# A change to a kernel

A Trainium2 kernel in Tile for eight cores. Each change is traced through the code before it is run; then its result is given, and at the end why.

## The inputs

From the reference program:

~~~python
kernel_name = 'mk_conv_seq_d2_conv_nhwc512_r4_9a4b52'
~~~

The reference program's inputs, by name, type and shape, before any split over the cores:

~~~text
x: bfloat16 [8, 56, 56, 128]
L0_conv_mlp_h1_w: bfloat16 [896, 448]
L0_conv_mlp_w1_w: bfloat16 [896, 448]
L0_conv_mlp_c_w: bfloat16 [128, 128]
L0_conv_reweight_h_w: bfloat16 [128, 128]
L0_conv_reweight_w_w: bfloat16 [128, 128]
L0_conv_param_h: bfloat16 [1, 448]
L0_conv_param_w: bfloat16 [1, 448]
L1_conv_wq: bfloat16 [128, 128]
L1_conv_bq: bfloat16 [128]
L1_conv_wk: bfloat16 [128, 128]
L1_conv_bk: bfloat16 [128]
L1_conv_wv: bfloat16 [128, 128]
L1_conv_bv: bfloat16 [128]
L1_conv_wo: bfloat16 [128, 128]
L1_conv_bo: bfloat16 [128]
L1_conv_ln_gamma: bfloat16 [128]
L1_conv_ln_beta: bfloat16 [128]
L1_conv_spatial_bias: bfloat16 [59, 59]
~~~

## The kernel

This version passes the check below. Lines that stand in the diff are not repeated here, as marked.

~~~python
import numpy as np
import ml_dtypes
import concourse.bass as bass
import concourse.tile as tile
from concourse import mybir
from contextlib import ExitStack
BF = mybir.dt.bfloat16
F16 = mybir.dt.float16
F32 = mybir.dt.float32
ACTF = mybir.ActivationFunctionType
ALU = mybir.AluOpType
PSUM = bass.MemoryType.PSUM
ENG = mybir.EngineType
H = 56
W = 56
C = 128
NG = 8
NF = 112
TOK = H * W
QC = 448
NCHUNK = TOK // QC
def input_shard_spec():
    return {"x": (("core_a", "core_b", "hbm"), None, None, None)}
def _constants():
    t = np.arange(448)
    ke = np.arange(226, 449, 2)
    ko = np.arange(225, 449, 2)
    cst = np.zeros((512, 4, NF), np.float64)
    for grp, ks in ((0, ke), (2, ko)):
        ang = 2 * np.pi * ((np.outer(t, ks)) % 896) / 896.0
        cst[:448, grp, :] = np.cos(ang)
        cst[:448, grp + 1, :] = -np.sin(ang)
    cst = cst.reshape(4, 128, 4, NF).transpose(1, 0, 2, 3)
    n = np.arange(448)
    dst = np.zeros((NF, 4, 448), np.float64)
    for grp, ks in ((0, ke), (2, ko)):
        ang = 2 * np.pi * ((np.outer(ks, 2 * n)) % 896) / 896.0
        wgt = np.where(ks == 448, 0.5, 1.0)[:, None]
        dst[:, grp, :] = -wgt * np.cos(ang)
        dst[:, grp + 1, :] = wgt * np.sin(ang)
    sel = np.zeros((128, 2, 56), np.float64)
    for hh in range(2):
        for w in range(56):
            sel[hh * 64 + w, hh, w] = 1.0
    b16 = ml_dtypes.bfloat16
    fold = np.concatenate([sel[:, 0] + sel[:, 1], sel[:, 0] - sel[:, 1]], axis=1)
    ident = np.concatenate([sel[:, 0], sel[:, 1]], axis=1)
    eye = np.eye(128)
# ... lines 49 to 55 stand in the diff
        small.astype(b16),
    )
NT = ((0, 128), (128, 96), (224, 128), (352, 96))
def kernel(tc, ins, outs):
    nc = tc.nc
    with ExitStack() as st:
        _body(tc, nc, ins, outs[0], st)
def _body(tc, nc, ins, out, st):
    cst_np, dst_np, small_np = _constants()
    cst_d = nc.inline_tensor(cst_np, name="dft_fwd")
    dst_d = nc.inline_tensor(dst_np, name="dft_inv")
    small_d = nc.inline_tensor(small_np, name="sel_small")
    x = ins["x"]
    xt = x.tensor if isinstance(x, bass.AP) else x
    x_off = x.offset if isinstance(x, bass.AP) else 0
    def xap(off, dims):
# ... lines 72 to 82 stand in the diff
    vH = keep.tile([128, 2, 8, 32], BF, name="vH")
    x1T = keep.tile([128, TOK], BF, name="x1T")
    x1k = keep.tile([128, TOK], BF, name="x1k")
    EA = keep.tile([128, 104, 88], BF, name="EA")
    EB = keep.tile([128, 104, 56], BF, name="EB")
    EH = keep.tile([128, 56, 56], BF, name="EH")
    woP = keep.tile([128, 2, 128], BF, name="woP")
    gam = keep.tile([112, 128], BF, name="gam")
    bet = keep.tile([112, 128], BF, name="bet")
# ... lines 92 to 100 stand in the diff
    l0w = pro.enter_context(tc.tile_pool(name="l0w", bufs=2))
    ps = pro.enter_context(tc.tile_pool(name="psp", bufs=8, space=PSUM))
# ... lines 103 to 115 stand in the diff
    sb = ins["L1_conv_spatial_bias"]
    nc.sync.dma_start(out=X[0][0:64], in_=xap(0, [[C, 64], [RS, 28], [1, C]]))
    nc.scalar.dma_start(out=X[0][64:120], in_=xap(28 * RS, [[C, 56], [RS, 28], [1, C]]))
    nc.gpsimd.dma_start(out=X[0][120:128], in_=xap(0, [[C, 8], [RS, 28], [1, C]]))
    nc.gpsimd.dma_start(out=small[:], in_=small_d[:, :])
    nc.sync.dma_start(
        out=frow[:, 0:59], in_=sb[:, 0:1].rearrange("a b -> b a"), allow_slow_non_contiguous=True
    )
    nc.sync.dma_start(out=X[1][0:56], in_=xap(0, [[RS, 56], [C, 28], [1, C]]))
    nc.scalar.dma_start(out=X[1][64:120], in_=xap(28 * C, [[RS, 56], [C, 28], [1, C]]))
    nc.gpsimd.dma_start(out=X[1][56:64], in_=xap(0, [[RS, 8], [C, 28], [1, C]]))
    nc.gpsimd.dma_start(out=X[1][120:128], in_=xap(0, [[RS, 8], [C, 28], [1, C]]))
    nc.scalar.dma_start(out=cst[:].rearrange("p a b c -> p (a b c)"), in_=cst_d[:, :])
    nc.gpsimd.dma_start(out=par[:, 0, :], in_=ins["L0_conv_param_h"][:, :])
    nc.gpsimd.dma_start(
        out=par[:, 1, :].rearrange("p (g h) -> p g h", g=8),
        in_=ins["L0_conv_param_w"][:, :].rearrange("p (h g) -> p g h", g=8),
        allow_slow_non_contiguous=True,
    )
# ... lines 135 to 175 stand in the diff
    nc.gpsimd.dma_start(out=bet[:], in_=ins["L1_conv_ln_beta"][:].partition_broadcast(112))
    nc.gpsimd.memset(ones[:], 1.0)
    nc.gpsimd.memset(neghalf[:], -0.5)
    nc.gpsimd.memset(wqk[:], 0.0)
    nc.gpsimd.memset(woP[:], 0.0)
    for g in range(2):
        for i in range(4):
            r0 = 64 * g + 16 * i
            nc.gpsimd.dma_start(
                out=woP[32 * i : 32 * i + 16, g, :], in_=ins["L1_conv_wo"][r0 : r0 + 16, :]
            )
    nc.gpsimd.memset(vA[:], 0.0)
    nc.gpsimd.memset(vH[:], 0.0)
    nc.gpsimd.memset(vA[:, :, :, 16:17], 1.0)
    nc.gpsimd.memset(vH[0:64, 0, :, 16:17], 1.0)
    nc.gpsimd.memset(vH[64:128, 1, :, 16:17], 1.0)
    flip = [0]
    def evac(o, i):
        flip[0] ^= 1
        if flip[0]:
            nc.vector.tensor_copy(o, i)
        else:
            nc.scalar.copy(o, i)
    Xg = [l0.tile([128, 8, 28 * 16], BF, name=f"Xg{b}") for b in range(2)]
    for b in range(2):
        for q in range(2):
            o = Xg[b][:, 4 * q : 4 * q + 4].rearrange("p g (j s) -> p g j s", s=16)
            i = X[b][:, :, 64 * q : 64 * q + 64].rearrange("p j (g s) -> p g j s", s=16)
            if q == 0:
                nc.vector.tensor_copy(o, i)
            else:
                nc.scalar.copy(o, i)
    tok = [None, None]
    U = [l0.tile([128, 4, 2, 448], F16, name=f"U{b}", tag=f"u{b}") for b in range(2)]
    rec = [l0.tile([128, 4, 512], BF, name=f"rec{b}") for b in range(2)]
    mlpT = [l0.tile([128, 4, 896], BF, name=f"mlpT{b}") for b in range(2)]
    hsb = [l0.tile([112, 4, 448], BF, name=f"hs{b}") for b in range(2)]
    abT = l0.tile([128, 2, 56], F32, name="abT")
    xT = l0.tile([128, TOK], BF, name="xT")
    thr = l0.tile([112, 2, 448], F32, name="thr")
    wT = l0.tile([128, 2, 128], BF, name="wT")
    wc = l0.tile([128, 128], F16, name="wc")
    for b in range(2):
        nc.gpsimd.memset(rec[b][:, :, 448:512], 0.0)
    def hview(ap, j):
        return ap.rearrange("p (hh j i w) -> p j i hh w", hh=2, j=7, i=4)[:, j]
    def wview(ap, j):
        return ap.rearrange("p (h ww j i) -> p j i ww h", ww=2, j=7, i=4)[:, j]
    def fold_in(b):
        for gh in range(2):
            for kt in range(4):
                rows_ = 128 if kt < 3 else 64
                p = bank()
                for gi in range(4):
                    nc.tensor.matmul(
                        p[:rows_, gi * 112 : gi * 112 + 112],
                        lhsT=Xg[b][:, 4 * gh + gi, 128 * kt : 128 * kt + rows_],
                        rhs=fold,
                        start=True,
                        stop=True,
                    )
                evac(
                    U[b][:rows_, kt].rearrange("p s (g w) -> p g s w", g=8)[:, 4 * gh : 4 * gh + 4],
                    p[:rows_, :448].rearrange("p (g s w) -> p g s w", g=4, s=2),
                )
    def thresholds():
        for b in range(2):
            p = bank()
            nc.tensor.matmul(p[:112, :448], lhsT=ones[:, 0:112], rhs=par[:, b, :], start=True, stop=True)
            nc.vector.tensor_scalar_max(thr[:, b, :], p[:112, :448], 0.0)
            nc.gpsimd.tensor_tensor(thr[:, b, :], thr[:, b, :], thr[:, b, :], op=ALU.mult)
    def small_weights():
        for i in range(2):
            p = bank(BF, (128, 128))
            nc.tensor.transpose(p[:], wsm[:, i, :], eye)
            evac(wT[:, i, :], p[:])
        p = bank()
# ... lines 253 to 278 stand in the diff
            for ob in range(7):
                nc.tensor.transpose(
                    p[:nn, ob * 128 : ob * 128 + 128], mlp[b][:, ob, n0 : n0 + nn], eye
                )
            evac(mlpT[b][:nn, nt, :], p[:nn, :])
    def x_transpose():
        for j in range(7):
            p = bank()
            for i in range(4):
                nc.tensor.matmul(
                    p[:, i * 112 : i * 112 + 112], lhsT=X[0][:, 4 * j + i, :], rhs=ident, start=True, stop=True
                )
            evac(hview(xT[:], j), p[:, :448].rearrange("p (i hh w) -> p i hh w", i=4, hh=2))
    def spectrum(b):
        hs = hsb[b]
        for par_i in range(2):
            pr = bank()
            pi = bank()
            for ri, pp in enumerate((pr, pi)):
                for kt in range(4):
                    rows_ = 128 if kt < 3 else 64
                    nc.tensor.matmul(
                        pp[:112, :448],
                        lhsT=cst[:rows_, kt, 2 * par_i + ri, :],
                        rhs=U[b][:rows_, kt, par_i, :],
                        start=kt == 0,
                        stop=kt == 3,
                    )
            s0 = l0w.tile([112, 448], F32, name="s0", tag="s0")
            s1 = l0w.tile([112, 448], F32, name="s1", tag="s1")
            nc.scalar.activation(s0[:], pr[:112, :448], ACTF.Square)
            nc.scalar.activation(s1[:], pi[:112, :448], ACTF.Square)
            nc.vector.tensor_add(s0[:], s0[:], s1[:])
            nc.vector.tensor_tensor(s1[:], s0[:], thr[:, b, :], op=ALU.is_lt)
            for ri, pp in enumerate((pr, pi)):
                nc.vector.scalar_tensor_tensor(
                    hs[:, 2 * par_i + ri, :], pp[:112, :448], 1.0 / 448.0, s1[:], op0=ALU.mult, op1=ALU.mult
                )
    def inverse(b):
        for nt, (n0, nn) in enumerate(NT):
            p = bank()
            for grp in range(4):
                nc.tensor.matmul(
                    p[:nn, :448],
                    lhsT=dst[:, grp, n0 : n0 + nn],
                    rhs=hsb[b][:, grp, :],
                    start=grp == 0,
                    stop=False,
                )
            hh = nt // 2
            t0 = 2 * (n0 - 224 * hh)
            for g in range(8):
                nc.tensor.matmul(
                    p[:nn, g * 56 : g * 56 + 56],
                    lhsT=Xg[b][:, g, t0 : t0 + 2 * nn : 2],
                    rhs=ident[:, hh * 56 : hh * 56 + 56],
                    start=False,
                    stop=g == 7,
                )
            evac(rec[b][:nn, nt, 0:448], p[:nn, :448])
    def mix(b):
        tok[b] = l0.tile([128, 28, C], BF, name=f"tok{b}", tag=f"mt{b}")
        for g in range(8):
            p = bank()
            for nt, (n0, nn) in enumerate(NT):
                for hh in range(2):
                    nc.tensor.matmul(
                        p[64 * hh : 64 * hh + 64, :448],
                        lhsT=rec[b][:nn, nt, 56 * g : 56 * g + 64],
                        rhs=mlpT[b][:nn, nt, 448 * hh : 448 * hh + 448],
                        start=nt == 0,
                        stop=nt == 3,
                    )
            evac(tok[b][:, :, 16 * g : 16 * g + 16], p[:, :448].rearrange("p (j s) -> p j s", s=16))
    def means(b):
        pm = bank()
        k = 0
        for src in (X[b], tok[b]):
            for j in range(28):
                nc.tensor.matmul(pm[:, :56], lhsT=src[:, j, :], rhs=fold[:, 0:56], start=k == 0, stop=k == 55)
                k += 1
        mT = l0w.tile([128, 56], BF, name="mT", tag="mT")
        nc.scalar.mul(mT[:], pm[:, :56], 1.0 / 56.0)
        pa = bank()
        nc.tensor.matmul(pa[:, :56], lhsT=wT[:, b, :], rhs=mT[:], start=True, stop=True)
        nc.scalar.copy(abT[:, b, :], pa[:, :56])
    def pre_sum(b, j, view):
        p = bank()
        nc.tensor.matmul(p[:, :448], lhsT=wc[:], rhs=view(xT[:], j), start=True, stop=False)
        for i in range(4):
            nc.tensor.matmul(
                p[:, i * 112 : i * 112 + 112], lhsT=tok[b][:, 4 * j + i, :], rhs=ident, start=False, stop=i == 3
            )
        return p[:, :448].rearrange("p (i hh w) -> p i hh w", i=4, hh=2)
    fold_in(0)
    thresholds()
    fold_in(1)
    spectrum(0)
    mlp_transpose(0)
    spectrum(1)
    small_weights()
    inverse(0)
    x_transpose()
    mix(0)
    mlp_transpose(1)
    inverse(1)
    means(0)
    A = l0.tile([128, TOK], BF, name="A", tag="u0")
    tB = l0.tile([128, TOK], BF, name="tB", tag="u1")
    for j in range(7):
        nc.scalar.copy(hview(A[:], j), pre_sum(0, j, hview))
    mix(1)
    for j in range(7):
        src = pre_sum(1, j, wview)
        sc = abT[:, 0, :].rearrange("p (ww j i) -> p j i ww", ww=2, j=7)[:, j].unsqueeze(3).to_broadcast([128, 4, 2, 56])
        nc.vector.tensor_tensor(wview(tB[:], j), src, sc, op=ALU.mult)
    means(1)
    for j in range(7):
        sl = slice(j * QC, j * QC + QC)
        av = A[:, sl].rearrange("p (h w) -> p h w", h=8)
        nc.gpsimd.tensor_tensor(
            av, av, abT[:, 1, 8 * j : 8 * j + 8].unsqueeze(2).to_broadcast([128, 8, 56]), op=ALU.mult
        )
        nc.vector.tensor_add(x1T[:, sl], A[:, sl], tB[:, sl])
        xv = x1T[:, sl].rearrange("p (a w) -> p a w", a=8)
        nc.vector.tensor_copy(
            x1k[:, 384 * j : 384 * j + 384].rearrange("p (t a b) -> p a t b", t=3, a=8),
            xv[:, :, 0:48].rearrange("p a (t b) -> p a t b", t=3)[:, :, :, ::-1],
        )
        nc.scalar.copy(
            x1k[:, 2688 + 64 * j : 2752 + 64 * j].rearrange("p (a b) -> p a b", a=8), xv[:, :, 48:56][:, :, ::-1]
        )
    def make_k(pb, j, g):
        sl = slice(j * QC, j * QC + QC)
        p = pb()
# ... lines 414 to 427 stand in the diff
            kt = t0 + i
            nc.tensor.matmul(
                p[:, i * 128 : i * 128 + 128],
                lhsT=x1k[:, 128 * kt : 128 * kt + 128],
                rhs=wqkv[:, 2, :],
                start=True,
                stop=True,
            )
        nc.vector.tensor_tensor(
            vA[:, t0 : t0 + 4, :, 0:16],
            p[:, :512].rearrange("p (t h d) -> p t h d", t=4, h=8),
            bvb[:].rearrange("p (h d) -> p h d", h=8).unsqueeze(1).to_broadcast([128, 4, 8, 16]),
            op=ALU.add,
        )
    def make_vh(pb):
        p = pb()
        for i in range(2):
            nc.tensor.matmul(
                p[64 * i : 64 * i + 64, 0:128], lhsT=x1k[:, 3072:3136], rhs=wqkv[:, 2, :], start=True, stop=True
            )
        for i in range(2):
            nc.vector.tensor_tensor(
                vH[64 * i : 64 * i + 64, i, :, 0:16],
                p[64 * i : 64 * i + 64, 0:128].rearrange("p (h d) -> p h d", h=8),
                bvb[64 * i : 64 * i + 64].rearrange("p (h d) -> p h d", h=8),
                op=ALU.add,
            )
    make_q(bank, 0, 0)
    make_k(bank, 0, 0)
    make_k(bank, 1, 0)
# ... lines 458 to 467 stand in the diff
    for c in range(NCHUNK):
        units += [(c, 0, kt, i) for kt in range(24) for i in range(4)]
        units += [(c, 2, 24, i) for i in range(4)]
        units += [(c, 1, kt, i) for kt in range(24) for i in range(4)]
    steps = [units[n : n + 3] for n in range(0, len(units), 3)]
    po_of = {}
    ctx_of = {}
    pm_of = {}
    jobs = []
    def window(kt, c):
        if kt < 21:
            hb, wc_ = kt // 3, kt % 3
            dh = 8 * c - 8 * hb + 48
            dw = 32 - 16 * wc_
            return EA[:, dh : dh + 8, dw : dw + 56]
        dh = 8 * c - 16 * (kt - 21) + 48
        return EB[:, dh : dh + 8, :]
    def front(n):
        grp = steps[n]
        nu = len(grp)
        sp = pS.tile([128, 3, 512], F32, name="sp", tag="sp")
        pr = wk.tile([128, 3, QC], BF, name="pr", tag="pr")
        pm = wk.tile([128, 3, QC], BF, name="pm", tag="pm", bufs=5)
        for u, (c, g, kt, i) in enumerate(grp):
            q0 = c * QC
            if g < 2:
                nc.tensor.matmul(
                    sp[:, u, :QC],
                    lhsT=kT[g][32 * i : 32 * i + 32, 128 * kt : 128 * kt + 128],
                    rhs=qT[g][32 * i : 32 * i + 32, q0 : q0 + QC],
                    start=True,
                    stop=True,
                )
            else:
                for gg in range(2):
                    for hf in range(2):
                        nc.tensor.matmul(
                            sp[64 * hf : 64 * hf + 64, u, 224 * gg : 224 * gg + 224],
                            lhsT=kT[gg][32 * i : 32 * i + 32, 3072:3136],
                            rhs=qT[gg][32 * i : 32 * i + 32, q0 + 224 * hf : q0 + 224 * hf + 224],
                            start=True,
                            stop=True,
                        )
        nc.scalar.activation(pr[:, :nu, :], sp[:, :nu, :QC], ACTF.Exp, scale=0.25)
        u = 0
        while u < nu:
            v = u
            while v < nu and grp[v][:3] == grp[u][:3]:
                v += 1
            c, g, kt, _ = grp[u]
            if g < 2:
                nc.vector.tensor_tensor(
                    pm[:, u:v, :].rearrange("p u (r w) -> p u r w", r=8),
                    pr[:, u:v, :].rearrange("p u (r w) -> p u r w", r=8),
                    window(kt, c).unsqueeze(1).to_broadcast([128, v - u, 8, 56]),
                    op=ALU.mult,
                )
            else:
                nc.vector.tensor_tensor(
                    pm[:, u:v, :].rearrange("p u (x r w) -> p (u x) r w", x=2, r=4),
                    pr[:, u:v, :].rearrange("p u (x r w) -> p (u x) r w", x=2, r=4),
                    EH[:, 8 * c : 8 * c + 4, :].unsqueeze(1).to_broadcast([128, 2 * (v - u), 4, 56]),
                    op=ALU.mult,
                )
            u = v
        pm_of[n] = pm
    def po_tile(c, g):
        if (c, g) not in po_of:
            po_of[(c, g)] = pO.tile([128, 512], F32, name="po", tag=f"po{g}")
        return po_of[(c, g)]
    def back(n):
        pm = pm_of.pop(n)
        for u, (c, g, kt, i) in enumerate(steps[n]):
            if g < 2:
                nc.tensor.matmul(
                    po_tile(c, g)[32 * i : 32 * i + 32, :QC],
                    lhsT=vA[:, kt, 4 * g + i, :],
                    rhs=pm[:, u, :],
                    start=g == 0 and kt == 0,
                    stop=g == 1 and kt == 23,
# ... lines 548 to 554 stand in the diff
                        nc.tensor.matmul(
                            po_tile(c, gg)[32 * i : 32 * i + 32, 224 * hf : 224 * hf + 224],
                            lhsT=vH[:, hf, 4 * gg + i, :],
                            rhs=pm[:, u, 224 * gg : 224 * gg + 224],
                            start=gg == 1 and hf == 0,
                            stop=gg == 0 and hf == 1,
# ... lines 561 to 584 stand in the diff
                lhsT=rc[:, 4 * t : 4 * t + 4].rearrange("p i d -> p (i d)"),
                rhs=eye[:112, :112],
                start=True,
# ... lines 588 to 636 stand in the diff
            y[:],
# ... lines 638 to 657 stand in the diff
            if j < 6:
                items.append(lambda j=j: make_v(pb, 4 * j))
        items.append(lambda: make_vh(pb))
        items.append(lambda: make_q(pb, 0, 1))
        for j in (6, 0, 1, 2, 3, 4, 5):
            items.append(lambda j=j: make_k(pb, j, 1))
# ... lines 664 to 669 stand in the diff
            active.append([0, jobs.pop(0)])
        for e in list(active):
            if e[0] > 0:
                e[0] -= 1
                if e[0] > 0:
                    continue
            try:
                e[0] = next(e[1])
# ... lines 678 to 683 stand in the diff
            if n < len(steps):
                front(n)
            if n >= LAG:
                back(n - LAG)
# ... lines 688 to 690 stand in the diff
~~~

## The check

Each version is built for the chip and then run in the instruction-level simulator with its race detector on. The run must end, and the outputs must be finite and agree with the reference within bounds. A version can fail by a data race, a semaphore race, a deadlock, NaN or inf, wrong values, a read of memory that it has not written, or a refusal by the build. The simulator fills memory that was never written with NaN and refuses most reads of bytes that still belong to an earlier tile. Tile gives a tile its slot at its first write; tiles of one tag take their slots in the order in which the code first writes them, while other ready work may be reordered; a deadlock over slots is found when the kernel is built.

## Change 1, to the kernel above

~~~diff
--- before.py
+++ after.py
@@ -49,7 +49,10 @@
     s4 = np.zeros((128, 4))
     for i in range(4):
         s4[32 * i + 16, i] = 1.0
-    small = np.concatenate([fold, ident, eye, s4], axis=1)
+    hsel = np.zeros((128, 32))
+    for i in range(4):
+        hsel[32 * i : 32 * i + 16, i] = 1.0
+    small = np.concatenate([fold, ident, eye, s4, hsel], axis=1)
     return (
         np.ascontiguousarray(cst.reshape(128, -1)).astype(np.float16),
         dst.reshape(NF, -1).astype(np.float16),
@@ -72,11 +75,12 @@
         return bass.AP(xt, x_off + off, dims)
     keep = st.enter_context(tc.tile_pool(name="keep", bufs=1))
     RS = W * C
-    small = keep.tile([128, 356], BF, name="small")
+    small = keep.tile([128, 388], BF, name="small")
     fold = small[:, 0:112]
     ident = small[:, 112:224]
     eye = small[:, 224:352]
     s4 = small[:, 352:356]
+    hsel = small[:, 356:388]
     qT = [keep.tile([128, TOK], BF, name=f"qT{g}") for g in range(2)]
     kT = [keep.tile([128, TOK], BF, name=f"kT{g}") for g in range(2)]
     vA = keep.tile([128, 24, 8, 32], BF, name="vA")
@@ -92,9 +96,13 @@
     bvb = keep.tile([128, 128], BF, name="bvb")
     rows = keep.tile([1, 128], BF, name="rows")
     ones = keep.tile([1, 448], BF, name="ones")
+    frow = keep.tile([1, 128], BF, name="frow")
+    lim = keep.tile([1, 2], F32, name="lim")
+    nmax = keep.tile([128, 8], F32, name="nmax")
+    flag = keep.tile([128, 1], mybir.dt.int32, name="flag")
     wqk = keep.tile([128, 2, 2, 4, 32], BF, name="wqk")
     wqkv = keep.tile([128, 3, 128], BF, name="wqkv")
-    bcol = keep.tile([128, 2, 2], F32, name="bcol")
+    bcol = keep.tile([128, 2], F32, name="bcol")
     neghalf = keep.tile([112, 4], F32, name="neghalf")
     pro = ExitStack()
     l0 = pro.enter_context(tc.tile_pool(name="l0", bufs=1))
@@ -103,13 +111,12 @@
     def bank(dt=F32, shape=(128, 512)):
         return ps.tile(list(shape), dt, name="bank", tag="bank")
     X = [l0.tile([128, 28, C], BF, name=f"X{b}") for b in range(2)]
-    frow = l0.tile([1, 128], BF, name="frow")
     par = l0.tile([1, 2, 448], BF, name="par")
     cst = l0.tile([128, 4, 4, NF], F16, name="cst")
     dst = l0.tile([NF, 4, 448], F16, name="dst")
     mlp = [l0.tile([128, 7, 448], BF, name=f"mlp{b}", tag=f"mt{b}") for b in range(2)]
     wsm = l0.tile([128, 3, 128], BF, name="wsm")
-    brow = l0.tile([1, 2, 128], BF, name="brow")
+    brow = l0.tile([1, 128], BF, name="brow")
     mlp_names = ("L0_conv_mlp_h1_w", "L0_conv_mlp_w1_w")
     def mlp_load(eng, b):
         eng.dma_start(out=mlp[b][:], in_=ins[mlp_names[b]][:, :].rearrange("(a p) i -> p a i", p=128))
@@ -135,41 +142,46 @@
     mlp_load(nc.scalar, 0)
     nc.scalar.dma_start(out=dst[:].rearrange("p a b -> p (a b)"), in_=dst_d[:, :])
     mlp_load(nc.scalar, 1)
+    def build_tables(row, tag, pool):
+        fe_d = nc.dram_tensor(f"fe_{tag}", [128], BF)
+        f2_d = nc.dram_tensor(f"f2_{tag}", [127, 112], BF)
+        nc.sync.dma_start(out=fe_d[:].unsqueeze(0), in_=row[:])
+        f2 = pool.tile([64, 112], BF, name="f2")
+        nc.sync.dma_start(out=f2[:, 55:112], in_=bass.AP(fe_d, 0, [[1, 64], [1, 57]]))
+        nc.vector.tensor_copy(f2[:, 0:55], f2[:, 110:55:-1])
+        nc.sync.dma_start(out=bass.AP(f2_d, 63 * 112, [[112, 64], [1, 112]]), in_=f2[:])
+        nc.sync.dma_start(
+            out=bass.AP(f2_d, 62 * 112, [[56, 2], [-112, 63], [1, 56]]),
+            in_=bass.AP(f2_d, 64 * 112, [[56, 2], [112, 63], [1, 56]]),
+        )
+        def f2ap(x0, y0, dims):
+            return bass.AP(f2_d, (63 + x0) * 112 + 55 + y0, dims)
+        for a in range(8):
+            nc.sync.dma_start(
+                out=EA[16 * a : 16 * a + 16], in_=f2ap(-48 - a, -47, [[1, 16], [112, 104], [1, 88]])
+            )
+        for a in range(16):
+            nc.sync.dma_start(
+                out=EB[8 * a : 8 * a + 8], in_=f2ap(-48 - a, -55, [[1, 8], [112, 104], [1, 56]])
+            )
+        for a in range(16):
+            off = -48 - a if a < 8 else -44 - (a - 8)
+            nc.sync.dma_start(
+                out=EH[8 * a : 8 * a + 8], in_=f2ap(off, -55, [[1, 8], [112, 56], [1, 56]])
+            )
     fe = l0.tile([1, 128], BF, name="fe")
     nc.vector.tensor_copy(frow[:, 59:128], frow[:, 58:59].to_broadcast([1, 69]))
     nc.scalar.activation(fe[:], frow[:], ACTF.Exp)
-    fe_d = nc.dram_tensor("fe_scratch", [128], BF)
-    f2_d = nc.dram_tensor("f2_scratch", [127, 112], BF)
-    nc.sync.dma_start(out=fe_d[:].unsqueeze(0), in_=fe[:])
-    f2 = l0.tile([64, 112], BF, name="f2")
-    nc.sync.dma_start(out=f2[:, 55:112], in_=bass.AP(fe_d, 0, [[1, 64], [1, 57]]))
-    nc.vector.tensor_copy(f2[:, 0:55], f2[:, 110:55:-1])
-    nc.sync.dma_start(out=bass.AP(f2_d, 63 * 112, [[112, 64], [1, 112]]), in_=f2[:])
-    nc.sync.dma_start(
-        out=bass.AP(f2_d, 62 * 112, [[56, 2], [-112, 63], [1, 56]]),
-        in_=bass.AP(f2_d, 64 * 112, [[56, 2], [112, 63], [1, 56]]),
-    )
-    def f2ap(x0, y0, dims):
-        return bass.AP(f2_d, (63 + x0) * 112 + 55 + y0, dims)
-    for a in range(8):
-        nc.sync.dma_start(
-            out=EA[16 * a : 16 * a + 16], in_=f2ap(-48 - a, -47, [[1, 16], [112, 104], [1, 88]])
-        )
-    for a in range(16):
-        nc.sync.dma_start(
-            out=EB[8 * a : 8 * a + 8], in_=f2ap(-48 - a, -55, [[1, 8], [112, 104], [1, 56]])
-        )
-    for a in range(16):
-        off = -48 - a if a < 8 else -44 - (a - 8)
-        nc.sync.dma_start(
-            out=EH[8 * a : 8 * a + 8], in_=f2ap(off, -55, [[1, 8], [112, 56], [1, 56]])
-        )
+    nc.vector.tensor_reduce(lim[:, 0:1], frow[:], axis=mybir.AxisListType.X, op=ALU.max, apply_absolute_value=True)
+    nc.vector.tensor_scalar(lim[:, 0:1], lim[:, 0:1], -3.9, 3.9 * 75.0, op0=ALU.mult, op1=ALU.add)
+    nc.vector.tensor_scalar_max(lim[:, 0:1], lim[:, 0:1], 0.0)
+    nc.vector.tensor_tensor(lim[:, 1:2], lim[:, 0:1], lim[:, 0:1], op=ALU.mult)
+    build_tables(fe, "exp", l0)
     for i, nm in enumerate(("L0_conv_reweight_h_w", "L0_conv_reweight_w_w", "L0_conv_mlp_c_w")):
         nc.gpsimd.dma_start(out=wsm[:, i, :], in_=ins[nm][:, :])
     for i, nm in enumerate(("L1_conv_wq", "L1_conv_wk", "L1_conv_wv")):
         nc.gpsimd.dma_start(out=wqkv[:, i, :], in_=ins[nm][:, :])
-    for i, nm in enumerate(("L1_conv_bq", "L1_conv_bk")):
-        nc.gpsimd.dma_start(out=brow[:, i, :], in_=ins[nm][:].unsqueeze(0))
+    nc.gpsimd.dma_start(out=brow[:], in_=ins["L1_conv_bq"][:].unsqueeze(0))
     nc.gpsimd.dma_start(out=rows[:], in_=ins["L1_conv_bo"][:].unsqueeze(0))
     nc.gpsimd.dma_start(out=bvb[:], in_=ins["L1_conv_bv"][:].partition_broadcast(128))
     nc.gpsimd.dma_start(out=gam[:], in_=ins["L1_conv_ln_gamma"][:].partition_broadcast(112))
@@ -253,26 +265,23 @@
         nc.tensor.matmul(p[:, :128], lhsT=wsm[:, 2, :], rhs=eye, start=True, stop=False)
         nc.tensor.matmul(p[:, :128], lhsT=eye, rhs=eye, start=False, stop=True)
         evac(wc[:], p[:, :128])
-        brp = l0.tile([1, 2, 2, 4, 32], BF, name="brp")
+        brp = l0.tile([1, 2, 4, 32], BF, name="brp")
         nc.gpsimd.memset(brp[:], 0.0)
+        nc.gpsimd.tensor_copy(brp[:, :, :, 0:16], brow[:].rearrange("p (g i d) -> p g i d", g=2, i=4))
         for i in range(2):
             nc.gpsimd.tensor_copy(
                 wqk[:, i, :, :, 0:16], wqkv[:, i, :].rearrange("p (g i d) -> p g i d", g=2, i=4)
             )
-            nc.gpsimd.tensor_copy(
-                brp[:, i, :, :, 0:16], brow[:, i, :].rearrange("p (g i d) -> p g i d", g=2, i=4)
-            )
         p = bank()
-        for i in range(2):
-            for g in range(2):
-                nc.tensor.matmul(
-                    p[:, 2 * i + g : 2 * i + g + 1],
-                    lhsT=brp[:, i, g].rearrange("p i d -> p (i d)"),
-                    rhs=ones[:, 0:1],
-                    start=True,
-                    stop=True,
-                )
-        nc.vector.tensor_copy(bcol[:].rearrange("p a b -> p (a b)"), p[:, 0:4])
+        for g in range(2):
+            nc.tensor.matmul(
+                p[:, g : g + 1],
+                lhsT=brp[:, g].rearrange("p i d -> p (i d)"),
+                rhs=ones[:, 0:1],
+                start=True,
+                stop=True,
+            )
+        nc.vector.tensor_copy(bcol[:], p[:, 0:2])
     def mlp_transpose(b):
         for nt, (n0, nn) in enumerate(NT):
             p = bank(BF, (128, 896))
@@ -414,14 +423,14 @@
         nc.tensor.matmul(
             p[:, :448], lhsT=wqk[:, 1, g].rearrange("p i d -> p (i d)"), rhs=x1k[:, sl], start=True, stop=True
         )
-        nc.vector.tensor_scalar_add(kT[g][:, sl], p[:, :448], bcol[:, 1, g : g + 1])
+        nc.vector.tensor_copy(kT[g][:, sl], p[:, :448])
     def make_q(pb, j, g):
         sl = slice(j * QC, j * QC + QC)
         p = pb()
         nc.tensor.matmul(
             p[:, :448], lhsT=wqk[:, 0, g].rearrange("p i d -> p (i d)"), rhs=x1T[:, sl], start=True, stop=True
         )
-        nc.vector.tensor_scalar_add(qT[g][:, sl], p[:, :448], bcol[:, 0, g : g + 1])
+        nc.vector.tensor_scalar_add(qT[g][:, sl], p[:, :448], bcol[:, g : g + 1])
     def make_v(pb, t0):
         p = pb()
         for i in range(4):
@@ -458,10 +467,11 @@
     make_v(bank, 0)
     make_v(bank, 4)
     pro.close()
-    wk = st.enter_context(tc.tile_pool(name="wk", bufs=4, reuse_waits="tile"))
-    wk1 = st.enter_context(tc.tile_pool(name="wk1", bufs=2, reuse_waits="tile"))
-    pS = st.enter_context(tc.tile_pool(name="pS", bufs=2, space=PSUM, reuse_waits="tile"))
-    pO = st.enter_context(tc.tile_pool(name="pO", bufs=1, space=PSUM, reuse_waits="tile"))
+    att = ExitStack()
+    wk = att.enter_context(tc.tile_pool(name="wk", bufs=4, reuse_waits="tile"))
+    wk1 = att.enter_context(tc.tile_pool(name="wk1", bufs=2, reuse_waits="tile"))
+    pS = att.enter_context(tc.tile_pool(name="pS", bufs=2, space=PSUM, reuse_waits="tile"))
+    pO = att.enter_context(tc.tile_pool(name="pO", bufs=1, space=PSUM, reuse_waits="tile"))
     def spare(g):
         return lambda: pO.tile([128, 512], F32, name="pmisc", tag=f"po{g}")
     units = []
@@ -548,7 +558,7 @@
                     skip_group_check=True,
                 )
                 if g == 1 and kt == 23 and i == 3:
-                    jobs.append(finish(c, 1))
+                    start_finish(c, 1)
             else:
                 for gg in range(2):
                     for hf in range(2):
@@ -561,24 +571,33 @@
                             skip_group_check=True,
                         )
                 if i == 3:
-                    jobs.append(finish(c, 0))
-    def finish(c, g):
-        po = po_of.pop((c, g))
-        cr = wk1.tile([128, QC], BF, name="cr", tag="cr")
+                    start_finish(c, 0)
+    def gather_out(c, stage, pool):
+        every = pool.tile([128, 8, 512], BF, name="every", tag="every")
+        with tc.collective(replica_groups=[list(range(8))], shared_outs=[every[:]], sems=1) as cc:
+            (recv,) = cc.sems
+            inc = cc.remote_dma_broadcast_einops(every[:], stage, remote_sem=recv, repeat="R p f -> S p R f")
+            cc.wait_inc(recv, inc, acquire=[every[:]])
+        nc.sync.dma_start(
+            out=bass.AP(out.tensor if isinstance(out, bass.AP) else out, c * QC * C, [[512, 112], [TOK * C, 8], [1, 512]]),
+            in_=every[:112],
+        )
+    def finish(c, g, po, pool, spare, xs, after, gather_out):
+        cr = pool.tile([128, QC], BF, name="cr", tag="cr")
         nc.vector.tensor_copy(cr[:], po[:, :QC])
         yield 2
-        pd = spare(g)()
+        pd = spare()
         for t in range(4):
             nc.tensor.matmul(
                 pd[:112, 4 * t : 4 * t + 4], lhsT=cr[:, 112 * t : 112 * t + 112], rhs=s4, start=True, stop=True
             )
-        rf = wk1.tile([112, 16], F32, name="rf", tag="rf")
+        rf = pool.tile([112, 16], F32, name="rf", tag="rf")
         nc.vector.reciprocal(rf[:], pd[:112, :16])
         yield 1
-        rc = wk1.tile([112, 16, 32], BF, name="rc", tag="rc")
+        rc = pool.tile([112, 16, 32], BF, name="rc", tag="rc")
         nc.vector.tensor_copy(rc[:], rf[:].unsqueeze(2).to_broadcast([112, 16, 32]))
         yield 2
-        pb = spare(g)()
+        pb = spare()
         for t in range(4):
             nc.tensor.matmul(
                 pb[:, 112 * t : 112 * t + 112],
@@ -588,49 +607,45 @@
                 stop=True,
             )
         yield 1
-        cn = wk1.tile([128, QC], BF, name="cn", tag=f"cn{g}")
+        cn = pool.tile([128, QC], BF, name="cn", tag=f"cn{g}")
         nc.vector.tensor_tensor(cn[:], cr[:], pb[:, :QC], op=ALU.mult)
         ctx_of[(c, g)] = cn
         if g == 0:
             yield 1
-            if c + 1 < NCHUNK:
-                make_q(spare(0), c + 1, 0)
-                yield 2
-                make_q(spare(0), c + 1, 1)
+            yield from after()
             return
         yield 2
-        q0 = c * QC
-        pj = spare(1)()
+        pj = spare()
         for t in range(4):
             o = pj[:112, 128 * t : 128 * t + 128]
             for gg in range(2):
                 nc.tensor.matmul(
                     o, lhsT=ctx_of[(c, gg)][:, t:QC:4], rhs=woP[:, gg, :], start=gg == 0, stop=False
                 )
-            nc.tensor.matmul(o, lhsT=x1T[:, q0 + t : q0 + QC : 4], rhs=eye, start=False, stop=False)
+            nc.tensor.matmul(o, lhsT=xs[:, t:QC:4], rhs=eye, start=False, stop=False)
             nc.tensor.matmul(o, lhsT=ones[:, 0:112], rhs=rows[:], start=False, stop=True)
             yield 1
-        rs = wk1.tile([112, 4, 128], F32, name="rs", tag="rs")
+        rs = pool.tile([112, 4, 128], F32, name="rs", tag="rs")
         nc.vector.tensor_copy(rs[:].rearrange("p t c -> p (t c)"), pj[:112, :])
         yield 1
-        stt = wk1.tile([112, 4, 6], F32, name="stt", tag="stt")
-        mv = wk1.tile([112, 4, 2], F32, name="mv", tag="mv")
+        stt = pool.tile([112, 4, 6], F32, name="stt", tag="stt")
+        mv = pool.tile([112, 4, 2], F32, name="mv", tag="mv")
         for t in range(4):
             nc.vector.bn_stats(stt[:, t, :], rs[:, t, :])
             nc.vector.bn_aggr(mv[:, t, :], stt[:, t, :])
             yield 1
-        rstd = wk1.tile([112, 4], F32, name="rstd", tag="rstd")
+        rstd = pool.tile([112, 4], F32, name="rstd", tag="rstd")
         nc.gpsimd.tensor_scalar(rstd[:], mv[:, :, 1], 1e-5, None, op0=ALU.add)
         nc.gpsimd.tensor_tensor(rstd[:], rstd[:], neghalf[:], op=ALU.pow)
         yield 2
-        y = wk1.tile([112, 4, 128], F32, name="y", tag="y")
+        y = pool.tile([112, 4, 128], F32, name="y", tag="y")
         for t in range(4):
             nc.vector.tensor_scalar(
                 y[:, t, :], rs[:, t, :], mv[:, t, 0:1], rstd[:, t : t + 1], op0=ALU.subtract, op1=ALU.mult
             )
             yield 1
         nc.gpsimd.tensor_tensor(y[:], y[:], gam[:].unsqueeze(1).to_broadcast([112, 4, 128]), op=ALU.mult)
-        stage = wk1.tile([128, 512], BF, name="stage", tag="stage")
+        stage = pool.tile([128, 512], BF, name="stage", tag="stage")
         nc.gpsimd.memset(stage[96:128, :], 0.0)
         nc.gpsimd.tensor_tensor(
             stage[:112].rearrange("p (t c) -> p t c", t=4),
@@ -638,20 +653,73 @@
             bet[:].unsqueeze(1).to_broadcast([112, 4, 128]),
             op=ALU.add,
         )
-        every = wk1.tile([128, 8, 512], BF, name="every", tag="every")
-        with tc.collective(replica_groups=[list(range(8))], shared_outs=[every[:]], sems=1) as cc:
+        gather_out(c, stage[:])
+    def norms(j):
+        sl = slice(j * QC, j * QC + QC)
+        tiles = (qT[0], qT[1], kT[0], kT[1])
+        sq = wk1.tile([128, 4, QC], BF, name="sq", tag="sq", bufs=1)
+        for t, src in enumerate(tiles):
+            nc.gpsimd.tensor_tensor(sq[:, t, :], src[:, sl], src[:, sl], op=ALU.mult)
+        yield 6
+        p = spare(0)()
+        for t in range(4):
+            nc.tensor.matmul(p[32 * t : 32 * t + 32, :QC], lhsT=hsel, rhs=sq[:, t, :], start=True, stop=True)
+        nc.vector.tensor_reduce(nmax[:, j : j + 1], p[:, :QC], axis=mybir.AxisListType.X, op=ALU.max)
+        yield 1
+    def raise_flag():
+        nm = wk1.tile([128, 1], BF, name="nm", bufs=1)
+        nc.vector.tensor_reduce(nm[:], nmax[:, 0:7], axis=mybir.AxisListType.X, op=ALU.max)
+        yield 1
+        p = spare(0)()
+        nc.tensor.matmul(p[0:1, 0:128], lhsT=nm[:], rhs=eye, start=True, stop=True)
+        row = wk1.tile([1, 128], F32, name="row", bufs=1)
+        nc.vector.tensor_copy(row[:], p[0:1, 0:128])
+        yield 1
+        top = wk1.tile([1, 2], F32, name="top", bufs=1)
+        fl1 = wk1.tile([1, 8], BF, name="fl1", bufs=1)
+        nc.vector.tensor_tensor(row[:, 0:64], row[:, 0:64], row[:, 64:128], op=ALU.mult)
+        nc.vector.tensor_reduce(top[:, 0:1], row[:, 0:64], axis=mybir.AxisListType.X, op=ALU.max)
+        nc.vector.tensor_tensor(top[:, 1:2], top[:, 0:1], lim[:, 1:2], op=ALU.is_lt)
+        nc.vector.tensor_scalar(
+            fl1[:], top[:, 1:2].to_broadcast([1, 8]), -1.0, 1.0, op0=ALU.mult, op1=ALU.add
+        )
+        yield 2
+        p = spare(0)()
+        nc.tensor.matmul(p[:, 0:8], lhsT=ones[:, 0:128], rhs=fl1[:], start=True, stop=True)
+        fl = wk1.tile([128, 8], BF, name="fl", bufs=1)
+        nc.vector.tensor_copy(fl[:], p[:, 0:8])
+        yield 2
+        fla = wk1.tile([128, 8, 8], BF, name="fla", bufs=1)
+        with tc.collective(replica_groups=[list(range(8))], shared_outs=[fla[:]], sems=1) as cc:
             (recv,) = cc.sems
-            inc = cc.remote_dma_broadcast_einops(every[:], stage[:], remote_sem=recv, repeat="R p f -> S p R f")
-            cc.wait_inc(recv, inc, acquire=[every[:]])
-        nc.sync.dma_start(
-            out=bass.AP(out.tensor if isinstance(out, bass.AP) else out, c * QC * C, [[512, 112], [TOK * C, 8], [1, 512]]),
-            in_=every[:112],
+            inc = cc.remote_dma_broadcast_einops(fla[:], fl[:], remote_sem=recv, repeat="R p f -> S p R f")
+            cc.wait_inc(recv, inc, acquire=[fla[:]])
+        fl2 = wk1.tile([128, 8], F32, name="fl2", bufs=1)
+        nc.gpsimd.tensor_copy(fl2[:], fla[:, :, 0])
+        for w in (4, 2, 1):
+            nc.gpsimd.tensor_tensor(fl2[:, 0:w], fl2[:, 0:w], fl2[:, w : 2 * w], op=ALU.add)
+        nc.gpsimd.tensor_copy(flag[:], fl2[:, 0:1])
+    def after_half(c):
+        def run():
+            if c + 1 < NCHUNK:
+                make_q(spare(0), c + 1, 0)
+                yield 2
+                make_q(spare(0), c + 1, 1)
+                yield 2
+                yield from norms(c + 1)
+                if c + 2 == NCHUNK:
+                    yield from raise_flag()
+        return run
+    def start_finish(c, g):
+        q0 = c * QC
+        jobs.append(
+            finish(
+                c, g, po_of.pop((c, g)), wk1, spare(g), x1T[:, q0 : q0 + QC], after_half(c),
+                lambda c, stage: gather_out(c, stage, wk1),
+            )
         )
     def produce():
         pb = spare(1)
-        items = []
-        for j in range(2, 7):
-            items += [lambda j=j: make_k(pb, j, 0), lambda j=j: make_v(pb, 4 * (j - 0) if j < 6 else -1)]
         items = []
         for j in range(2, 7):
             items.append(lambda j=j: make_k(pb, j, 0))
@@ -664,6 +732,7 @@
         for it in items:
             it()
             yield 1
+        yield from norms(0)
     active = []
     def tick():
         while jobs:
@@ -678,6 +747,116 @@
             except StopIteration:
                 active.remove(e)
     LAG = 3
+    def guarded():
+        with ExitStack() as es:
+            gp = es.enter_context(tc.tile_pool(name="gp", bufs=1))
+            gw = es.enter_context(tc.tile_pool(name="gw", bufs=2))
+            gS = es.enter_context(tc.tile_pool(name="gS", bufs=4, space=PSUM))
+            gO = es.enter_context(tc.tile_pool(name="gO", bufs=1, space=PSUM))
+            f4 = gp.tile([1, 128], BF, name="f4")
+            nc.vector.tensor_scalar(f4[:], frow[:], 4.0, None, op0=ALU.mult)
+            build_tables(f4, "raw", gp)
+            stages = gp.tile([128, NCHUNK, 512], BF, name="stages")
+            with tc.For_i(0, NCHUNK, 1) as c:
+                cols = bass.ds(c * QC, QC)
+                drow = bass.ds(c * 8, 56)
+                qc = [gp.tile([128, QC], BF, name=f"qc{g}") for g in range(2)]
+                xc = gp.tile([128, QC], BF, name="xc")
+                ta = gp.tile([128, 56, 88], BF, name="ta")
+                tb = gp.tile([128, 56, 56], BF, name="tb")
+                th = gp.tile([64, 8, 56], BF, name="th")
+                for g in range(2):
+                    nc.vector.tensor_copy(qc[g][:], qT[g][:, cols])
+                nc.vector.tensor_copy(xc[:], x1T[:, cols])
+                nc.vector.tensor_copy(ta[:], EA[:, drow, :])
+                nc.vector.tensor_copy(tb[:], EB[:, drow, :])
+                nc.vector.tensor_copy(th[:], EH[0:64, bass.ds(c * 8, 8), :])
+                def biases(kt):
+                    if kt < 21:
+                        dh, dw = 48 - 8 * (kt // 3), 32 - 16 * (kt % 3)
+                        return ta[:, dh : dh + 8, dw : dw + 56]
+                    if kt < 24:
+                        dh = 48 - 16 * (kt - 21)
+                        return tb[:, dh : dh + 8, :]
+                    return th[:]
+                def scores(g, i, kt, shift=None):
+                    r = 128 if kt < 24 else 64
+                    p = gS.tile([128, 512], F32, name="gs", tag="gs")
+                    nc.tensor.matmul(
+                        p[:r, :QC],
+                        lhsT=kT[g][32 * i : 32 * i + 32, 128 * kt : 128 * kt + r],
+                        rhs=qc[g][32 * i : 32 * i + 32, :],
+                        start=True,
+                        stop=False,
+                    )
+                    nc.tensor.matmul(p[:r, :QC], lhsT=eye[:r, :r], rhs=biases(kt), start=False, stop=shift is None)
+                    if shift is not None:
+                        nc.tensor.matmul(p[:r, :QC], lhsT=ones[:, 0:r], rhs=shift, start=False, stop=True)
+                    return r, p
+                def misc():
+                    return gO.tile([128, 512], F32, name="gm", tag="gm")
+                for g in range(2):
+                    po = gO.tile([128, 512], F32, name="gpo", tag=f"gpo{g}")
+                    for i in range(4):
+                        top = gw.tile([128, QC], F32, name="top", tag="top")
+                        for kt in range(25):
+                            r, p = scores(g, i, kt)
+                            if kt == 0:
+                                nc.vector.tensor_copy(top[:], p[:, :QC])
+                            else:
+                                nc.vector.tensor_tensor(top[:r], top[:r], p[:r, :QC], op=ALU.max)
+                        tob = gw.tile([128, QC], BF, name="tob", tag="tob")
+                        nc.vector.tensor_copy(tob[:], top[:])
+                        pm_ = misc()
+                        for t in range(4):
+                            nc.tensor.matmul(
+                                pm_[:112, 128 * t : 128 * t + 128],
+                                lhsT=tob[:, 112 * t : 112 * t + 112],
+                                rhs=eye,
+                                start=True,
+                                stop=True,
+                            )
+                        m4 = gw.tile([112, 4], BF, name="m4", tag="m4")
+                        nc.vector.tensor_reduce(
+                            m4[:],
+                            pm_[:112, :].rearrange("p (t k) -> p t k", t=4),
+                            axis=mybir.AxisListType.X,
+                            op=ALU.max,
+                        )
+                        nc.vector.tensor_scalar(m4[:], m4[:], -1.0, None, op0=ALU.mult)
+                        pn = misc()
+                        for t in range(4):
+                            nc.tensor.matmul(
+                                pn[0:1, 112 * t : 112 * t + 112],
+                                lhsT=m4[:, t : t + 1],
+                                rhs=eye[:112, :112],
+                                start=True,
+                                stop=True,
+                            )
+                        shift = gw.tile([1, QC], BF, name="shift", tag="shift")
+                        nc.vector.tensor_copy(shift[:], pn[0:1, :QC])
+                        for kt in range(25):
+                            r, p = scores(g, i, kt, shift[:])
+                            pe = gw.tile([128, QC], BF, name="pe", tag="pe")
+                            nc.scalar.activation(pe[:r], p[:r, :QC], ACTF.Exp, scale=0.25)
+                            vv = vA[:, kt, 4 * g + i, :] if kt < 24 else vH[0:64, 0, 4 * g + i, :]
+                            nc.tensor.matmul(
+                                po[32 * i : 32 * i + 32, :QC],
+                                lhsT=vv,
+                                rhs=pe[:r],
+                                start=kt == 0,
+                                stop=kt == 24,
+                                skip_group_check=True,
+                            )
+                    for _ in finish(
+                        0, g, po, gw, misc, xc, lambda: (),
+                        lambda _, stage: nc.vector.tensor_copy(
+                            stages[:, bass.ds(c, 1), :], stage.unsqueeze(1)
+                        ),
+                    ):
+                        pass
+            for c in range(NCHUNK):
+                gather_out(c, stages[:, c, :], gw)
     jobs.append(produce())
     with tc.manual_schedule(engines={ENG.PE, ENG.Activation, ENG.DVE}):
         for n in range(len(steps) + LAG):
@@ -688,3 +867,7 @@
             tick()
         while active:
             tick()
+    att.close()
+    unsafe = nc.values_load(flag[0:1, 0:1], min_val=0, max_val=8)
+    with tc.If(unsafe > 0):
+        guarded()
~~~

### Trace

1. Hunks in diff order.
   - `_constants`: adds `hsel` [128,32]; `small` is widened.
   - `small` tile 356→388 columns, with the view `hsel = small[:, 356:388]`.
   - `keep`: `frow` moves in; `lim`, `nmax`, `flag` are new; `bcol` becomes [128,2].
   - `l0`: `brow` becomes [1,128].
   - `build_tables(row, tag, pool)` wraps the EA/EB/EH table code; `lim` is computed; the bk load is dropped.
   - `small_weights`: `brp` loses its q/k axis, and p[:, 0:2] goes to `bcol`.
   - `make_k` becomes a plain copy; `make_q` uses `bcol[:, g:g+1]`.
   - The attention pools go under `att`.
   - `finish` takes `po`, `pool`, `spare`, `xs`, `after`, `gather_out`.
   - New `norms`, `raise_flag`, `after_half`, `start_finish`; PSUM tag po0 through `spare(0)`; a flag collective into `fla`.
   - `produce` ends with `yield from norms(0)`.
   - `guarded` gets its own pools, a loop and an `If`.

2. Constants: 112 + 112 + 128 + 4 + 32 = 388, which equals the tile width, and hsel sits at 112+112+128+4 = 356. Column i of `hsel` has ones on rows 32i to 32i+15, the 16 live head rows. The matmul into `p[32 * t : 32 * t + 32, :QC]` has K=128 and M=32, so all 32 output rows are written, 28 of them with zeros. Four values of t cover all 128 partitions before the reduce reads `p[:, :QC]`. This closes.

3. Does dropping bk change values? With q' = q + bq, the score is q'·(k + bk) = q'·k + q'·bk. The last term is the same for every key of one query, and the softmax removes it. `make_k` no longer reads `bcol`, and `make_q` reads columns 0 and 1, both written by `nc.vector.tensor_copy(bcol[:], p[:, 0:2])`. The `brp` gaps are memset before the copy. This closes.

4. `lim`: 3.9·(75 − max|f|), clipped at 0, then squared. The test compares max|q|²·max|k|² with it. Rows 0:64 hold q for both groups and 64:128 hold k, so the product `row[:, 0:64]` × `row[:, 64:128]` pairs like with like. `frow` columns 0:59 come by DMA and 59:128 by the copy, both before the reduce. `nmax[:, 0:7]` needs columns 0 to 6: column 0 from `produce`, columns 1 to 6 from `after_half(0)` to `after_half(5)`. The writers exist.

5. The PSUM slots. `pO` has bufs=1, so tag po0 is one slot shared by `po_tile(c, 0)` and every `spare(0)()` tile. A chunk has 96 + 4 + 96 = 196 units, three per step. `back(n - LAG)` runs at iteration n with LAG = 3, and then `tick()` follows. For chunk 0, `po_tile(0, 0)` is first written by `back(0)` at n = 3. Its last accumulating matmuls belong to the `(0, 2, 24, i)` units, numbers 96 to 99, in steps 32 and 33. `start_finish(c, 0)` therefore fires in `back(33)`, at n = 36, and the read that frees the tile is `nc.vector.tensor_copy(cr[:], po[:, :QC])` in that tick. The slot is occupied from n = 3 to n = 36.

6. Does the longer `after_half` fit in the free window? The next owner, `po_tile(1, 0)`, begins at unit 196, step 65, n = 68, so 32 ticks separate it from n = 36. For chunk 5 the same spacing holds to within a step. Counting ticks from `finish` start: cr at 0, pd at 2, rc at 3, pb at 5, cn at 6, `make_q` at 7 and 9, squares at 11, the norms matmul at 17. Then `raise_flag` at 18, its PSUM tiles at 19 and 22, and the collective at 24. The last po0 use, 22, is below 32. This use is safe.

7. The other caller of `norms` is `produce`. It is queued by `jobs.append(produce())` before the loop, so its first item runs in the tick of n = 0. The items are: for j = 2 to 6, five `make_k` and four `make_v` (`if j < 6`), making nine; then one `make_vh`, one `make_q`, and seven `make_k` of group 1. The total is 18, each followed by `yield 1`. A yield of 1 resumes at the next tick, so the items occupy n = 0 to 17. Their PSUM is `pb = spare(1)`, tag po1, first needed by `po_tile(0, 1)` at unit 96, step 32, n = 35. The items themselves are clear of it.

8. After the 18th item, `yield from norms(0)` starts at n = 18. The four gpsimd products into `sq` are issued there, and `yield 6` resumes at n = 24. Then come `p = spare(0)()` and the matmul `nc.tensor.matmul(p[32 * t : 32 * t + 32, :QC], lhsT=hsel, ...)`. The tag is po0, not the po1 that the rest of `produce` uses. Is po0 free at n = 24? By step 5 it is held from n = 3 to n = 36. At n = 24, `back(21)` has just added units 63 to 65 (kt 15 and 16 of 24), and `back(22)` to `back(33)` are still to be written after this tick.

9. Could the norm matmul simply be delayed until the slot is free? The code sits in `tc.manual_schedule(engines={ENG.PE, ENG.Activation, ENG.DVE})`, which keeps the PE stream in written order. The norm matmul stands in that stream before the matmuls of `back(22)` to `back(33)`. It needs the slot of `po_tile(0, 0)`. That slot is released only after the DVE copy into `cr`, which reads the sum that those later PE matmuls complete. So the norm matmul waits on the copy, the copy waits on matmuls behind it on the same engine, and those wait for their turn after the norm matmul. The cycle is closed.

10. Could a changed tick count rescue it? The norm matmul would have to come before n = 3 or after the copy at n = 36. There are 18 items plus a delay of six, and no yield in the printed `produce` adds twelve more ticks. The omitted neighbours of the loop show front, back and then tick. The order inside one tick does not matter at n = 24. A second slot is not available: `bufs=1` stands in the moved `pO` line.

11. The remaining places, briefly. `flag` is the sum over all eight cores' entries, so every core takes the same branch around the collectives in `guarded`. `att.close()` precedes the new PSUM pools there: gS with 4 slots plus gm, gpo0 and gpo1 makes 7 banks of 8. In `guarded` the shift is rounded to BF16, but it is the same for all keys of a query, so it cancels. The `nmax` reduce on VectorE has one PSUM input, as the Trainium skill allows on its PSUM page; gpsimd touches only SBUF tiles in `norms` and `raise_flag`. Whether the builder accepts every argument of the new reduces cannot be settled from the printed lines; nothing printed shows a refusal.

12. Weighing: arithmetic, coverage and the later uses of po0 hold. The one fault found is `norms(0)` taking tag po0 at n = 24, in the middle of chunk 0's accumulation in the sole po0 slot. It does not depend on data or timing, since the PE order is fixed and slots go in written order. The forecast is a slot deadlock, expected already when the kernel is built, before any value can be compared.

Verdict before the run: it deadlocks (chance of passing: 4 in 100).

### Result

The version deadlocked.

~~~text
concourse.bass_interp.DeadlockException: Deadlock detected!
Tile stage_4125 (needed by I-4126, InstMemset from kernel.py::649) is waiting for a slot of tag 'stage' (without tag= or offset=, a tile's tag is its name) of pool 'wk1' (bufs=2); all of that tag's slots are held by stage_2377, stage_3251.
Tile sq_1803 (needed by I-1806, InstTensorTensor from kernel.py::662) is waiting for a slot of tag 'sq' (without tag= or offset=, a tile's tag is its name) of pool 'wk1' (bufs=1); all of that tag's slots are held by sq_1410.
Tile pmisc_1483 (needed by I-1484, InstMatmult from kernel.py::666) is waiting for a slot of tag 'po0' of pool 'pO' (bufs=1); all of that tag's slots are held by po_1177.
If the tiles on a line above must be live at the same time, raise bufs= for their tag or give some of them another tag.
Core 0, ins I-1485, InstMatmult from kernel.py::666 deadlocked waiting for instruction I-1484, InstMatmult from kernel.py::666 to start in instruction I-1485
Core 0, ins I-1486, InstMatmult from kernel.py::666 deadlocked waiting for instruction I-1485, InstMatmult from kernel.py::666 to start in instruction I-1486
Core 0, ins I-1488, InstTensorReduce from kernel.py::667 deadlocked waiting for instruction I-1485, InstMatmult from kernel.py::666 to complete in instruction I-1488
Core 0, ins I-1488, InstTensorReduce from kernel.py::667 deadlocked waiting for instruction I-1487, InstMatmult from kernel.py::666 to complete in instruction I-1488
Core 0, ins I-1488, InstTensorReduce from kernel.py::667 deadlocked waiting for instruction I-1486, Inst
~~~

## Trying a fix

Steps 8 and 9 found it: `pmisc_1483`, needed by I-1484 at line 666, waits for slot `po0` of `pO`, held by `po_1177`. A repair must give `norms(0)` a free bank; `po1` is free until n = 35, whereas delaying needs a schedule change.

~~~diff
--- before.py
+++ after.py
@@ -655,5 +655,5 @@
         )
         gather_out(c, stage[:])
-    def norms(j):
+    def norms(j, pb):
         sl = slice(j * QC, j * QC + QC)
         tiles = (qT[0], qT[1], kT[0], kT[1])
@@ -662,5 +662,5 @@
             nc.gpsimd.tensor_tensor(sq[:, t, :], src[:, sl], src[:, sl], op=ALU.mult)
         yield 6
-        p = spare(0)()
+        p = pb()
         for t in range(4):
             nc.tensor.matmul(p[32 * t : 32 * t + 32, :QC], lhsT=hsel, rhs=sq[:, t, :], start=True, stop=True)
@@ -707,5 +707,5 @@
                 make_q(spare(0), c + 1, 1)
                 yield 2
-                yield from norms(c + 1)
+                yield from norms(c + 1, spare(0))
                 if c + 2 == NCHUNK:
                     yield from raise_flag()
@@ -733,5 +733,5 @@
             it()
             yield 1
-        yield from norms(0)
+        yield from norms(0, pb)
     active = []
     def tick():
~~~

The norm matmuls of chunk 0 now take `po1` at n = 24 and the VectorE reduce frees it in the same tick, eleven ticks before `po_tile(0, 1)`. Later calls keep `po0` in its free window, and no bank is added. The remaining risk is a fault that the deadlock hid, in the flag collective, the dynamic loop or the collectives inside the conditional arm; it outweighs any doubt about the slots. Chance of passing: 70 in 100.

The patched version passed the check.

The run confirms that taking `po1` for `norms(0)` removes the deadlock and that nothing behind it fails the check; the patched version was not run on a chip. The patch cures the fault, and the flag and the guarded path stay. The run does not show whether the check's inputs ever take the branch to `guarded()`, so the values computed there are not proven.

## Why change 1 failed

The rule is the slot rule of the check: with `bufs=1`, a new tile of a tag waits until the last use of the tile before it, and under a fixed PE order that last use may not depend on matmuls written behind the new tile's own. Before the change, `produce` took only `spare(1)`, and `spare(0)` was taken only in `finish`, after the accumulator had been copied to `cr`.

On a chip. The build stops while the instructions are being ordered, so no program exists and nothing reaches a chip.

The trace in hindsight. Steps 7 to 9 decided it, and their counts hold. Step 9 rested on reading `manual_schedule` as a fixed PE order; the message's chain of matmuls, I-1485 on I-1484 and I-1486 on I-1485, agrees with it. The patched version keeps `spare(0)` for the `after_half` norms and `raise_flag`, with the norm at the same tick, so step 6's clearance held there. Step 11's doubt over the builder's acceptance of the new reduces is settled by that pass.

To carry over. When a helper that takes a scratch PSUM tile is called from a second generator, count the tick at which it takes its one-slot tag and compare that with the span in which the accumulator of the same tag is live. Here the same `spare(0)` was safe after a chunk's half and unsafe in `produce`.
